# A change to a kernel

A Trainium2 kernel in raw Bass. Each change is traced through the code before it is run; then its result is given, and at the end why.

## The inputs

The reference program's inputs, by name, type and shape:

~~~text
L0_attn_x: float32 [4, 1024, 128]
L0_attn_time_decay: float32 [1, 1, 128]
L0_attn_time_first: float32 [1, 1, 128]
L0_attn_time_mix_k: float32 [1, 1, 128]
L0_attn_time_mix_v: float32 [1, 1, 128]
L0_attn_time_mix_r: float32 [1, 1, 128]
L0_attn_Wk: float32 [128, 128]
L0_attn_Wv: float32 [128, 128]
L0_attn_Wr: float32 [128, 128]
L0_attn_Wo: float32 [128, 128]
L0_ffn_w_gate: int32 [384, 128]
L0_ffn_w_up: int32 [384, 128]
L0_ffn_w_down: int32 [128, 384]
L1_attn_Wq: float32 [128, 128]
L1_attn_bq: float32 [128]
L1_attn_Wk: float32 [128, 128]
L1_attn_bk: float32 [128]
L1_attn_Wv: float32 [128, 128]
L1_attn_bv: float32 [128]
L1_attn_Wo: float32 [128, 128]
L1_attn_bo: float32 [128]
L1_ffn_ln_gamma: float32 [128]
L1_ffn_ln_beta: float32 [128]
L1_ffn_abel_w: float32 [128, 128]
L1_ffn_abel_b: float32 [128]
L1_ffn_moe_gate_w: float32 [128, 8]
L1_ffn_moe_gate_b: float32 [8]
L1_ffn_ew1: float32 [8, 128, 256]
L1_ffn_eb1: float32 [8, 256]
L1_ffn_ew2: float32 [8, 256, 128]
L1_ffn_eb2: float32 [8, 128]
L1_ffn_gens: float32 [3, 128, 128]
L1_ffn_gc_w: float32 [256, 1]
L1_ffn_gc_b: float32 [1]
~~~

## The kernel

This version passes the check below. Parts that the changes do not touch are left out, as marked.

~~~python
from contextlib import ExitStack
import concourse.bass as bass
from concourse import mybir
ALU = mybir.AluOpType
ACT = mybir.ActivationFunctionType
F32 = mybir.dt.float32
F16 = mybir.dt.float16
I32 = mybir.dt.int32
U32 = mybir.dt.uint32
AX = mybir.AxisListType
RMAX = bass.bass_isa.ReduceOp.max
P = 128
TILES = 4
CH = P * TILES
LN_EPS = 1e-5
FLOW_EPS = 1e-6
QSCALE = 1.0 / 127.0
# ... lines 18 to 20 left out
HEADS = 16
HD = P // HEADS
# ... lines 23 to 26 left out
    before = [v for v in range(u) if MM1_BANK[v] == MM1_BANK[u]]
# ... lines 28 to 30 left out
def after(eng, sem, count):
    if isinstance(count, int) and count <= 0:
        return
    eng.wait_ge(sem, count)
# ... lines 35 to 38 left out
class Chain:
    def __init__(self, eng, sem, per_chunk=0):
        self.eng, self.sem, self.per_chunk = eng, sem, per_chunk
        self.base = self.n = 0
    def at(self, chunk):
        self.base, self.n = self.per_chunk * chunk, 0
    def link(self, instruction, wait=None):
        instruction.then_inc(self.sem, 1)
        self.n += 1
        if wait:
            wait(self.eng, self.sem, self.base + self.n)
        else:
            self.eng.wait_ge(self.sem, self.base + self.n)
    def close(self):
        assert self.n == self.per_chunk, (self.n, self.per_chunk)
# ... lines 54 to 64 left out
    def take(self, dims, dt=F32, parts=P):
        n = 1
        for d in dims:
            n *= d
        words = n if dt != F16 else n // 2
        view = self.whole[0:parts, self.used:self.used + words]
        self.used += words
        assert self.used <= self.whole.shape[1], self.used
        if dt != F32:
            view = view.bitcast(dt)
        if len(dims) == 2:
            view = view.rearrange("p (a b) -> p a b", a=dims[0])
        if len(dims) == 3:
            view = view.rearrange("p (a b c) -> p a b c", a=dims[0], b=dims[1])
        return view
def macaron_kernel(nc, ins, out):
# ... lines 81 to 83 left out
    NT = TOK // P
# ... lines 85 to 91 left out
    with ctx:
        ctx.enter_context(nc.allow_non_contiguous_dma(reason="small vectors and permuted rows of weights"))
        def sb(name, shape, dt=F32):
            return ctx.enter_context(nc.sbuf_tensor(name, shape, dt))
        def sem(name):
            return ctx.enter_context(nc.semaphore(name))
        bank = [ctx.enter_context(nc.psum_tensor(f"bank{i}", [P, CH], F32)) for i in range(8)]
# ... lines 99 to 109 left out
        rstd = sb("rstd", [P, NT])
        nbias = sb("nbias", [P, NT])
# ... lines 112 to 140 left out
        ones = sb("ones", [1, P])
# ... lines 142 to 145 left out
        fw = sb("fw", [P, 4, P])
        WoR = sb("WoR", [P, HD, P])
        WvR = sb("WvR", [P, HD, P])
        bvR = sb("bvR", [P, HD])
        fb = sb("fb", [P, 2])
        bo = sb("bo", [1, P])
# ... lines 152 to 158 stand in the diff
        sm.wf = a.take([3, HB * P])
        sm.wa = a.take([4, P])
        sm.ew1 = a.take([NU, P])
        sm.ew2 = a.take([NU, P])
        sm.ab = a.take([P])
# ... lines 164 to 180 left out
        sm.R = a.take([P])
# ... lines 182 to 198 left out
        tm.xv = a.take([CH])
# ... lines 200 to 211 left out
        tm.den = a.take([CH])
        tm.lnd = a.take([CH])
# ... lines 214 to 220 left out
        mo.xn = a.take([CH])
# ... lines 222 to 242 left out
        mo.tg = a.take([CH])
        a = Arena(arena)
        fl = Buffers()
        fl.NRM = a.take([2, CH])
# ... lines 247 to 254 stand in the diff
        fl.Cq = a.take([CH])
        fl.Cks = a.take([CH])
# ... lines 257 to 272 stand in the diff
        fl.kv = a.take([2, CH])
        fl.S = a.take([HD, CH])
        fl.pd = a.take([4, CH])
        S0 = Semaphores()
# ... lines 277 to 323 left out
        LN.rstd = sem("norm_rstd")
# ... lines 325 to 344 left out
        TM.own = sem("mix_own")
        TM.xn = sem("mix_xn")
        TM.d = sem("mix_d")
        TM.xkvr = sem("mix_xkvr")
        TM.kv = sem("mix_kv")
# ... lines 350 to 355 left out
        TM.den = sem("mix_den")
# ... lines 357 to 364 left out
        MO.own = sem("moe_own")
        MO.xhi = sem("moe_xhi")
        MO.xlo = sem("moe_xlo")
        MO.xn = sem("moe_xn")
# ... lines 369 to 390 left out
        FL = Semaphores()
        FL.z = sem("flow_z")
        FL.tr = sem("flow_tr")
        FL.x = sem("flow_x")
        FL.own = sem("flow_own")
        FL.inv = sem("flow_inv")
        FL.xn = sem("flow_xn")
        FL.qk = sem("flow_qk")
        FL.sig = sem("flow_sig")
        FL.nqk = sem("flow_nqk")
# ... lines 401 to 407 stand in the diff
        FL.kv = sem("flow_kv")
        FL.s = sem("flow_s")
        FL.pd = sem("flow_pd")
        FL.out = sem("flow_out")
        N_CONST = 10
        N_MOE = 13
        N_FLOW = 4 + 2 + 1 + 2 * (2 * HD - 1)
        CREDIT = 1
        def wait_apart(eng, sem, count):
            eng.wait_ge(sem, count)
            eng.memset(spare[:, 0:1], 0.0)
        def stages(eng, ffn0, mixing, experts, flow):
# ... lines 420 to 424 left out
            eng.wait_ge(FF.x, NCH + CREDIT)
            mixing(TM, 0, 2)
            eng.wait_ge(TM.x, NCH + CREDIT)
            ffn0(FF, NCH, 3)
            eng.wait_ge(FF.x, 2 * NCH + CREDIT)
# ... lines 430 to 432 left out
            eng.wait_ge(FL.x, NCH + CREDIT)
# ... lines 434 to 440 left out
        def _(sp):
# ... lines 442 to 472 left out
            for dst, src in moe_loads:
                sp.dma_start(dst, src).then_inc(S0.w_moe, 16)
            for k, name in enumerate(("Wq", "Wk", "Wv", "Wo")):
                sp.dma_start(fw[:, k, :], ins[f"L1_attn_{name}"]).then_inc(S0.w_flow, 16)
# ... lines 477 to 494 left out
        def _(pool):
# ... lines 496 to 527 left out
            def norm(number, twice=False):
                def link(instruction):
                    norm_chain.link(instruction)
                pool.wait_ge(LN.var, number)
                for part in (slice(0, TILES), slice(TILES, NT)):
# ... lines 533 to 545 left out
                    pool.memset(pool_spare[:, :], 0.0).then_inc(LN.rstd, 1)
            def ffn0(S, first, number):
                norm(number)
                def step(i, p, lead, mid, lag):
                    if mid:
                        for j in range(HB):
                            u = HB * p + j
                            pool.wait_ge(S.hhi, HB * i + j + 1)
                            pool.tensor_tensor(f0.hlo[:, u, :], f0.h[:, u % 2, :], f0.hhi[:, u, :],
                                               ALU.subtract).then_inc(S.hlo, 1)
                pipeline(pool, first, NCH, step)
            def mixing(S, first, number):
                norm(number)
                pool.wait_ge(S.init, 1)
                def step(i, p, lead, mid, lag):
# ... lines 561 to 565 left out
                    if lead:
                        n = (1 - p) * CH
                        pool.wait_ge(S.xn, i + 2)
                        pool.tensor_tensor(tm.D, tm.XN[:, 1 + n:1 + n + CH], tm.XN[:, n:n + CH],
                                           ALU.subtract).then_inc(S.d, 1)
# ... lines 571 to 578 left out
            def experts(S, first, number):
                norm(number, twice=True)
                def step(i, p, lead, mid, lag):
                    def low(u):
                        pool.wait_ge(S.hhi, NU * i + u + 1)
                        pool.tensor_tensor(mo.hlo[:, u % 8, :], mo.hw[:, u % 4, :], mo.hhi[:, u % 8, :],
                                           ALU.subtract).then_inc(S.hlo, 1)
                    for u in range(NU):
                        if mid:
                            low(u)
                pipeline(pool, first, NCH, step)
            def flow(S, first, number):
                norm(number)
                pool.iota(fl.NRM.rearrange("p a n -> p (a n)"), [[1, 2 * CH]], base=1, channel_multiplier=0,
# ... lines 593 to 608 stand in the diff
        @block.scalar
        def _(act):
            A = act.activation
            def setup():
                act.wait_ge(S0.w_gens, 16)
                A(sm.Gabs, sm.G, ACT.Abs).then_inc(S0.gabs, 1)
                for k in range(3):
                    act.wait_ge(S0.trf, k + 1)
                    A(f0hi[:, k, :], bank[k][:, 0:HB * P], ACT.Copy).then_inc(S0.f0hi, 1)
                act.wait_ge(S0.trw, 1)
                A(waT[:, :, :].rearrange("p a b -> p (a b)"), bank[3][:, :], ACT.Copy).then_inc(S0.act, 1)
                A(wneg[:, :], tvec[:, 0:1], ACT.Exp).then_inc(S0.decay, 1)
                act.wait_ge(S0.gtp, 1)
                A(sm.GT.rearrange("p a b -> p (a b)"), bank[6][:, 0:NROT * P], ACT.Copy).then_inc(S0.gt, 1)
                act.wait_ge(S0.w_moe, 16 * N_MOE)
                A(ew1hi[:, :, :], sm.ew1, ACT.Copy, scale=WS).then_inc(S0.e1hi, 1)
                A(abhi[:, :], sm.ab, ACT.Copy, scale=WS).then_inc(S0.e1hi, 1)
                act.wait_ge(S0.rtp, 1)
                A(sm.rotT.rearrange("p a b -> p (a b)"), bank[7][:, 0:NROT * P], ACT.Copy).then_inc(S0.pair, 1)
                act.wait_ge(S0.mtp, 1)
                A(sm.MT, bank[6][:, 0:P], ACT.Copy).then_inc(S0.mt, 1)
                act.wait_ge(S0.rp, 1)
                A(sm.R, bank[7][:, 0:P], ACT.Copy).then_inc(S0.r, 1)
                act.wait_ge(S0.small, 1)
                for n in range(2):
                    A(sm.eb2T[:, n, :], bank[4][:, 0:E], ACT.Copy).then_inc(S0.eb2T, 1)
                for g in range(NU // TILES):
                    act.wait_ge(S0.ft, g + 1)
                    A(sm.blkT.rearrange("p a b -> p (a b)"), bank[0][:, :], ACT.Copy).then_inc(S0.fT, 1)
                    act.wait_ge(S0.fm, g + 1)
                    A(ew2hi[:, TILES * g:TILES * g + TILES, :].rearrange("p a b -> p (a b)"), bank[1][:, :],
                      ACT.Copy, scale=WS).then_inc(S0.fhi, 1)
                act.wait_ge(S0.fm, NU // TILES + 1)
                A(ebhi[:, :], bank[2][0:2 * E, 0:P], ACT.Copy, scale=WS).then_inc(S0.fhi, 1)
            def normalise(z, zp, c, sem, first, number, scale, bias, tiles=range(TILES)):
                if tiles[0] == 0 and isinstance(c, int) and c < first + 2:
                    act.wait_ge(LN.rstd, 2 * number - (c == first))
                for t in tiles:
                    tile = (c - first) * TILES + t
                    last = A(z[:, zp, t * P:(t + 1) * P], X[:, bass.ds((c - first) * CH + t * P, P)], ACT.Identity,
                             bias=bias[:, bass.ds(tile, 1)], scale=scale[:, bass.ds(tile, 1)])
                if tiles[-1] == TILES - 1:
                    last.then_inc(sem, 1)
            def ffn0(S, first, number):
                def step(i, p, lead, mid, lag):
                    def low(j):
                        act.wait_ge(S.h, HB * i + j + 1)
                        A(f0.hhi[:, HB * p + j, :], f0.h[:, (HB * p + j) % 2, :], ACT.Copy).then_inc(S.hhi, 1)
                    for j in range(HB):
                        if mid:
                            act.wait_ge(S.gu, HB * i + j + 1)
                            A(f0.sg[:, (HB * p + j) % 2, :], bank[1 + (HB * p + j) % 2][:, :], ACT.Silu,
                              scale=QSCALE).then_inc(S.sg, 1)
# ... lines 662 to 665 left out
                        if lag and j == 1:
                            act.wait_ge(S.down_mm, i)
                            A(f0.y, bank[5][:, :], ACT.Copy).then_inc(S.y, 1)
                    if lead:
                        act.wait_ge(S.tr, i + 2)
                        A(f0.xhi[:, 1 - p, :], bank[0][:, :], ACT.Copy).then_inc(S.xhi, 1)
# ... lines 672 to 674 left out
            def mixing(S, first, number):
                def step(i, p, lead, mid, lag):
                    if mid:
                        o = p * CH
                        act.wait_ge(S.args, 3 * i + 1)
                        A(tm.ex[:, 0, :], tm.arg[:, 0, :], ACT.Exp).then_inc(S.ex, 1)
                        act.wait_ge(S.args, 3 * i + 2)
                        A(tm.ex[:, 1, :], tm.arg[:, 1, :], ACT.Exp).then_inc(S.ex, 1)
                        act.wait_ge(S.args, 3 * i + 3)
                        A(tm.ex[:, 3, :], tm.arg[:, 3, :], ACT.Exp).then_inc(S.ex, 1)
                        act.wait_ge(S.arg3, i + 1)
                        A(tm.ex[:, 2, :], tm.arg[:, 2, :], ACT.Exp).then_inc(S.ex, 1)
                    if lead:
# ... lines 688 to 690 left out
                        A(tm.XN[:, n:n + CH], bank[0][:, :], ACT.Copy).then_inc(S.xn, 1)
                    if mid:
                        act.wait_ge(S.kv, 3 * i + 3)
                        A(tm.sr, bank[3 + 3 * p][:, :], ACT.Sigmoid).then_inc(S.sr, 1)
                        act.wait_ge(S.den, i + 1)
                        A(tm.lnd, tm.den, ACT.Ln).then_inc(S.dex, 1)
                        act.wait_ge(S.dex, 2 * i + 1)
                        A(tm.r0, tm.lnd, ACT.Exp, scale=-1.0).then_inc(S.dex, 1)
                pipeline(act, first, NCH, step)
            def experts(S, first, number):
                def step(i, p, lead, mid, lag):
                    def high(c, u):
                        act.wait_ge(S.hw, NU * c + u + 1)
                        after(act, S.mm2, NU * c + u - 7)
                        A(mo.hhi[:, u % 8, :], mo.hw[:, u % 4, :], ACT.Copy).then_inc(S.hhi, 1)
                    for u in range(NU):
                        if mid:
                            act.wait_ge(S.mm1, NU * i + u + 1)
                            after(act, S.hw, NU * i + u - 3)
                            A(mo.hf[:, u % 4, :], bank[MM1_BANK[u]][:, :], ACT.Gelu, scale=1.0 / WS,
                              bias=eb1[:, u:u + 1]).then_inc(S.gelu, 1)
                            if u:
# ... lines 713 to 719 stand in the diff
                        if lag and u == 9:
                            act.wait_ge(S.gate, i)
                            A(mo.tg, bank[6][:, :], ACT.Tanh, scale=0.5, bias=gcbh[:, :]).then_inc(S.tg, 1)
                        if lead and u == 10:
                            act.wait_ge(S.dtop, i + 2)
                            A(mo.th, mo.dtop, ACT.Tanh, scale=0.5).then_inc(S.th, 1)
                        if lead and u == NU - 1:
                            act.wait_ge(S.abel_mm, i + 2)
                            A(mo.ab[:, 1 - p, :], bank[6][:, :], ACT.Gelu, scale=1.0 / WS, bias=abel_b[:, :])\
                                .then_inc(S.abel, 1)
                    if mid:
                        high(i, NU - 1)
# ... lines 732 to 758 stand in the diff
        @block.vector
        def _(dve):
            TS, TT, STT = dve.tensor_scalar, dve.tensor_tensor, dve.scalar_tensor_tensor
            flat = "p a b -> p (a b)"
            def setup():
                chain = Chain(dve, S0.dve)
# ... lines 765 to 770 left out
                dve.tensor_reduce(sm.rowsum, sm.Gabs, AX.X, ALU.add).then_inc(S0.rowsum, 1)
                chain.link(dve.reciprocal(sm.cneg.rearrange(flat), sm.thr.rearrange(flat)))
                chain.link(TS(sm.cneg.rearrange(flat), sm.cneg.rearrange(flat), 0.5, -1.0, ALU.mult, ALU.add))
                for k in range(3):
                    dve.wait_ge(S0.f0hi, k + 1)
                    TT(f0lo[:, k, :], bank[k][:, 0:HB * P], f0hi[:, k, :], ALU.subtract).then_inc(S0.f0lo, 1)
# ... lines 777 to 780 left out
                chain.link(TT(sm.shrink, sm.active, sm.cneg, ALU.mult))
                chain.link(TS(sm.shrink, sm.shrink, 1.0, None, ALU.add))
# ... lines 783 to 790 left out
                for n, k in enumerate(range(TAYLOR - 1, 0, -1)):
                    dve.wait_ge(S0.hp, n + 1)
                    STT(out=sm.rot.rearrange(flat), in0=bank[6][:, 0:NROT * P], scalar=1.0 / k,
                        in1=sm.ident3.rearrange(flat), op0=ALU.mult, op1=ALU.add).then_inc(S0.rot, 1)
# ... lines 795 to 877 left out
            def mixing(S, first, number):
                variances(number)
                own = Chain(dve, S.own, 7)
# ... lines 881 to 940 left out
            def experts(S, first, number):
                variances(number)
                own = Chain(dve, S.own, 12)
                def step(i, p, lead, mid, lag):
                    n = 1 - p
                    for u in range(NU):
                        if lag and u == 4:
                            dve.wait_ge(S.mm2, NU * i)
                            STT(out=mo.dm, in0=bank[5][:, :], scalar=1.0 / WS, in1=mo.ab[:, n, :],
                                op0=ALU.mult, op1=ALU.subtract).then_inc(S.dm, 1)
# ... lines 951 to 956 left out
                        if lead and u == 6:
                            dve.wait_ge(S.xn, i + 2)
                            dve.tensor_copy(mo.xhi[:, n, :], mo.xn).then_inc(S.xhi, 1)
                            dve.wait_ge(S.xhi, i + 2)
                            TT(mo.xlo[:, n, :], mo.xn, mo.xhi[:, n, :], ALU.subtract).then_inc(S.xlo, 1)
                        if lead and u == 7:
                            dve.wait_ge(S.z, i + 2)
                            if isinstance(i, int) and i < first + 1:
                                dve.wait_ge(LN.rstd, 2 * number - (i + 1 == first))
# ... lines 966 to 977 left out
                        if lead and u == 8:
                            own.at(i + 1)
                            dve.wait_ge(S.logits, i + 2)
                            own.link(TT(mo.lgs, bank[7][:, 0:TILES * E].rearrange("p (t e) -> p t e", e=E),
                                        gate_b4[:, :, :], ALU.add), wait_apart)
# ... lines 983 to 985 left out
                            TT(mo.dtop.rearrange("p (t o) -> p t o", o=1), mo.top[:, :, 0:1], mo.top[:, :, 1:2],
                               ALU.subtract).then_inc(S.dtop, 1)
# ... lines 988 to 991 left out
                            for m in range(2):
                                own.link(TT(mo.eq[:, m, :, :], iota8[:, :, :],
                                            mo.topf[:, :, m:m + 1].to_broadcast([P, TILES, E]), ALU.is_equal))
                        if lead and u == 11:
                            dve.wait_ge(S.th, i + 2)
                            own.link(TS(mo.w12[:, 0, :], mo.th, 0.5, 0.5, ALU.mult, ALU.add))
                            own.link(TS(mo.w12[:, 1, :], mo.th, -0.5, 0.5, ALU.mult, ALU.add))
                            for m in range(2):
                                wm = mo.w12[:, m, :].rearrange("p (t o) -> p t o", o=1)
                                own.link(TT(mo.eq[:, m, :, :], mo.eq[:, m, :, :],
                                            wm.to_broadcast([P, TILES, E]), ALU.mult))
                            own.link(TT(mo.wd, mo.eq[:, 0, :, :], mo.eq[:, 1, :, :], ALU.add))
                            own.link(dve.tensor_copy(mo.wp[:, :, 0:E], mo.wd))
                            own.close()
                            TT(mo.wp[:, :, E:2 * E], mo.wd, mo.wp[:, :, 0:E], ALU.subtract).then_inc(S.wpair, 1)
                        if lag and u == 13:
# ... lines 1008 to 1013 left out
                        if lead and u == 13:
                            dve.wait_ge(S.wpT, i + 2)
                            dve.tensor_copy(mo.wT[:, n, :], bank[7][0:2 * E, 0:CH // 2].bitcast(F16))\
                               .then_inc(S.wT, 1)
# ... lines 1018 to 1024 stand in the diff
                for n, sem in enumerate((S.x, S.kv, S.out)):
                    dve.memset(spare[:, 1 + n:2 + n], 0.0).then_inc(sem, CREDIT)
                scan = dve.tensor_tensor_scan
                def running(buffer, values, p, start):
                    return scan(buffer, onecol[:, 0:1].to_broadcast([P, CH]), values,
# ... lines 1030 to 1093 stand in the diff
            setup()
            dve.wait_ge(S0.x_first, 16)
            dve.wait_ge(S0.x_rest, 16 * (NCH - 1))
            with dve.Fori(0, NCH) as c:
                tile_stats(c)
            stages(dve, ffn0, mixing, experts, flow)
        @block.tensor
        def _(pe):
            mm, tr = pe.matmul, pe.transpose
            def three(dst, whi, wlo, xhi, xlo, start=True, stop=True):
                mm(dst, whi, xhi, start=start, stop=False, skip_group_check=True)
                mm(dst, whi, xlo, start=False, stop=False, skip_group_check=True)
                return mm(dst, wlo, xhi, start=False, stop=stop, skip_group_check=True)
            def setup():
# ... lines 1108 to 1141 left out
                mm(bank[6][:, 0:P], sm.rot[:, 1, :], sm.rotT[:, 0, :], start=True, stop=True).then_inc(S0.mtp, 1)
                pe.wait_ge(S0.mt, 1)
                mm(bank[7][:, 0:P], sm.MT, sm.rot[:, 2, :], start=True, stop=True).then_inc(S0.rp, 1)
# ... lines 1145 to 1147 left out
                mm(bank[5][:, E:E + 1], ones[:, :], gcb[:, :], start=True, stop=True).then_inc(S0.small2, 1)
# ... lines 1149 to 1167 left out
            def ffn0(S, first, number):
                def step(i, p, lead, mid, lag):
# ... lines 1170 to 1190 left out
                    if lag:
                        pe.wait_ge(S.y, i)
                        after(pe, S.x, i - 1 + CREDIT)
                        for t in range(TILES):
                            tok = slice(t * P, (t + 1) * P)
# ... lines 1196 to 1198 left out
            def mixing(S, first, number):
                def step(i, p, lead, mid, lag):
                    if mid:
                        for m, x in enumerate((tm.xk, tm.xv, tm.xr)):
                            pe.wait_ge(S.xkvr, 3 * i + m + 1)
                            mm(bank[1 + 3 * p + m][:, :], waT[:, m, :], x, start=True, stop=True)\
                                .then_inc(S.kv, 1)
                    if lag:
                        pe.wait_ge(S.y, i)
                        after(pe, S.x, i - 1 + CREDIT)
                        for t in range(TILES):
                            tok = slice(t * P, (t + 1) * P)
# ... lines 1211 to 1215 left out
            def experts(S, first, number):
                def step(i, p, lead, mid, lag):
                    n = 1 - p
                    def second(c, cp, u):
                        pe.wait_ge(S.hlo, NU * c + u + 1)
                        if u == 0:
                            after(pe, S.dm, c)
                            mm(bank[5][:, :], ebhi[:, :], mo.wT[:, cp, :], start=True, stop=False,
                               skip_group_check=True)
                            mm(bank[5][:, :], eblo[:, :], mo.wT[:, cp, :], start=False, stop=False,
                               skip_group_check=True)
                        three(bank[5][:, :], ew2hi[:, u, :], ew2lo[:, u, :], mo.hhi[:, u % 8, :],
                              mo.hlo[:, u % 8, :], start=False, stop=(u == NU - 1)).then_inc(S.mm2, 1)
                    for u in range(NU):
                        if mid:
                            if u == 0:
                                pe.wait_ge(S.xlo, i + 1)
                            if u % EB == 0:
# ... lines 1234 to 1236 left out
                                after(pe, S.hw, NU * i + EB * (e - 1))
                                mm(bank[3 + e % 2][:, :], sel[:, e, :], mo.wT[:, p, :], start=True, stop=True)\
                                    .then_inc(S.wb, 1)
                            after(pe, S.gelu, NU * i + bank_free(u))
                            three(bank[MM1_BANK[u]][:, :], ew1hi[:, u, :], ew1lo[:, u, :], mo.xhi[:, p, :],
                                  mo.xlo[:, p, :]).then_inc(S.mm1, 1)
                        if lag and u < SKEW - 1:
                            for v in range(NU - SKEW + u, NU - SKEW + u + (2 if u == SKEW - 2 else 1)):
# ... lines 1245 to 1251 stand in the diff
                            pe.wait_ge(S.dm, i)
                            if lead:
                                pe.wait_ge(S.xn, i + 2)
                            mm(bank[6][:, :], gc12w[:, :], mo.ab[:, n, :], start=True, stop=False)
                            mm(bank[6][:, :], gc2w[:, :], mo.dm, start=False, stop=True).then_inc(S.gate, 1)
                        if lead and u == 7:
                            pe.wait_ge(S.xn, i + 2)
                            for t in range(TILES):
                                last = mm(bank[7][:, t * E:(t + 1) * E], mo.xn[:, t * P:(t + 1) * P], gate_w[:, :],
                                          start=True, stop=True)
                            last.then_inc(S.logits, 1)
                        if lag and u == 12:
                            pe.wait_ge(S.r, i)
                            for t in range(TILES):
                                tok = slice(t * P, (t + 1) * P)
                                last = tr(bank[6][:, tok], mo.r[:, tok], ident[:, :])
                            last.then_inc(S.rT, 1)
                        if lead and u == 13:
# ... lines 1270 to 1274 left out
                        if lead and u == NU - 1:
                            if lag:
                                pe.wait_ge(S.x, i)
                            pe.wait_ge(S.xlo, i + 2)
                            three(bank[6][:, :], abhi[:, :], ablo[:, :], mo.xhi[:, n, :], mo.xlo[:, n, :])\
                                .then_inc(S.abel_mm, 1)
# ... lines 1281 to 1331 stand in the diff
_INS = ["L0_attn_x", "L0_attn_time_decay", "L0_attn_time_first", "L0_attn_time_mix_k", "L0_attn_time_mix_v",
        "L0_attn_time_mix_r", "L0_attn_Wk", "L0_attn_Wv", "L0_attn_Wr", "L0_attn_Wo", "L0_ffn_w_gate",
        "L0_ffn_w_up", "L0_ffn_w_down", "L1_attn_Wq", "L1_attn_bq", "L1_attn_Wk", "L1_attn_bk", "L1_attn_Wv",
        "L1_attn_bv", "L1_attn_Wo", "L1_attn_bo", "L1_ffn_ln_gamma", "L1_ffn_ln_beta", "L1_ffn_abel_w",
# ... lines 1336 to 1353 left out
~~~

## The check

Each version is built for the chip and then run in the instruction-level simulator with its race detector on. The run must end, and the outputs must be finite and agree with the reference within bounds. A version can fail by a data race, a semaphore race, a deadlock, NaN or inf, wrong values, a read of memory that it has not written, or a refusal by the build. The simulator fills memory that was never written with NaN and refuses most reads of bytes that still belong to an earlier tile. The race detector takes semaphore waits and drains, with what follows from them, as order. Queue order serves between TensorE's matmuls and transposes, except in the row-tile case below; on another engine it does not order a compute instruction's write after an earlier compute instruction's read, whatever the distance. It also counts as data races, when nothing orders them, two engines on one PSUM bank and 32-partition quadrant, reads included; two matmuls from different row tiles of one tiling mode into one bank and quadrant; and two Pool instructions in which different Q7 cores both read or both write the same 16 partitions, the cores being counted from each operand's start partition. A wait on an engine's compute instruction covers its earlier compute instructions. Most reads of SBUF or PSUM bytes last written under another tensor's name are refused, padding included.

## Change 1, to the kernel above

~~~diff
--- before.py
+++ after.py
@@ -152,7 +152,7 @@
         blockones = sb("blockones", [P, P])
         zcol = sb("zcol", [P, 1])
         onecol = sb("onecol", [P, 1])
-        arena = sb("arena", [P, 27000])
+        arena = sb("arena", [P, 32500])
         a = Arena(arena)
         sm = Buffers()
         sm.wi = a.take([3, HB * P], I32)
@@ -247,8 +247,8 @@
         fl.INV = a.take([2, CH])
         fl.z = a.take([2, CH])
         fl.xn = a.take([2, CH])
-        fl.q = a.take([CH])
-        fl.k = a.take([CH])
+        fl.q = a.take([2, CH])
+        fl.k = a.take([2, CH])
         fl.NQ = a.take([CH])
         fl.NK = a.take([CH])
         fl.Ck = a.take([CH])
@@ -257,16 +257,16 @@
         fl.Cqs = a.take([CH])
         fl.Cc = a.take([CH])
         fl.pr = a.take([2, CH])
-        fl.lnd = a.take([2, CH])
-        fl.r = a.take([2, CH])
-        fl.t = a.take([CH])
-        fl.rd = a.take([2, CH])
-        fl.ks = a.take([CH])
+        fl.lnd = a.take([3, CH])
+        fl.r = a.take([3, CH])
+        fl.t = a.take([3, CH])
+        fl.xv = a.take([2, CH])
+        fl.rd = a.take([3, CH])
+        fl.ks = a.take([2, CH])
         fl.c = a.take([2, CH])
         fl.sa = a.take([CH])
         fl.cs = a.take([CH])
-        fl.rc = a.take([CH])
-        fl.m1 = a.take([CH])
+        fl.csnk = a.take([CH])
         fl.kc = a.take([2, CH])
         fl.qr = a.take([CH])
         fl.qq = a.take([2, CH])
@@ -401,7 +401,15 @@
         FL.pr = sem("flow_pr")
         FL.den = sem("flow_den")
         FL.lnr = sem("flow_lnr")
-        FL.sa_cs = sem("flow_sa_cs")
+        FL.sa = sem("flow_sa")
+        FL.cs = sem("flow_cs")
+        FL.cc = sem("flow_cc")
+        FL.lnc = sem("flow_lnc")
+        FL.rd = sem("flow_rd")
+        FL.qr = sem("flow_qr")
+        FL.qq = sem("flow_qq")
+        FL.csnk = sem("flow_csnk")
+        FL.xv = sem("flow_xv")
         FL.c12 = sem("flow_c12")
         FL.kcqq = sem("flow_kcqq")
         FL.v = sem("flow_v")
@@ -593,16 +601,33 @@
                           allow_small_or_imprecise_dtypes=True).then_inc(S0.nrm, 1)
                 pool.wait_ge(S0.nrm, 1)
                 def step(i, p, lead, mid, lag):
-                    if mid:
-                        pool.wait_ge(S.sig, 2 * i + 2)
-                        pool.tensor_tensor(fl.NK, fl.k, fl.NRM[:, p, :], ALU.mult).then_inc(S.nqk, 1)
-                        pool.tensor_tensor(fl.NQ, fl.q, fl.NRM[:, p, :], ALU.mult).then_inc(S.nqk, 1)
-                    for o in range(HD):
-                        if lag:
+                    def weigh(*turns):
+                        for o in turns if lag else ():
                             pool.wait_ge(S.s, HD * (i - 1) + o + 1)
                             after(pool, S.out, HD * (i - 1) + max(o - 3, 0) + CREDIT)
                             pool.tensor_tensor(fl.pd[:, o % 4, :], fl.S[:, o, :], fl.qq[:, 1 - p, :],
                                                ALU.mult).then_inc(S.pd, 1)
+                    if mid:
+                        pool.wait_ge(S.sig, 2 * i + 2)
+                        after(pool, S.csnk, i)
+                        pool.tensor_tensor(fl.NK, fl.k[:, p, :], fl.NRM[:, p, :], ALU.mult).then_inc(S.nqk, 1)
+                        pool.tensor_tensor(fl.NQ, fl.q[:, p, :], fl.NRM[:, p, :], ALU.mult).then_inc(S.nqk, 1)
+                    if lag:
+                        pool.wait_ge(S.qq, i)
+                    weigh(0, 1, 2)
+                    if mid:
+                        pool.wait_ge(S.rd, 2 * i + 1)
+                        pool.tensor_tensor(fl.qr, fl.q[:, p, :], fl.rd[:, 0, :], ALU.mult).then_inc(S.qr, 1)
+                    weigh(3)
+                    if mid:
+                        pool.wait_ge(S.cs, i + 1)
+                        pool.tensor_tensor(fl.csnk, fl.cs, fl.NK, ALU.mult).then_inc(S.csnk, 1)
+                    weigh(4)
+                    if mid:
+                        pool.wait_ge(S.sa, i + 1)
+                        pool.wait_ge(S.qr, i + 1)
+                        pool.tensor_tensor(fl.qq[:, p, :], fl.qr, fl.sa, ALU.mult).then_inc(S.qq, 1)
+                    weigh(5, 6, 7)
                 pipeline(pool, first, NCH, step)
             setup()
             stages(pool, ffn0, mixing, experts, flow)
@@ -713,7 +738,7 @@
                                 high(i, u - 1)
                         if lead and u < TILES:
                             normalise(mo.z2, 1 - p, i + 1, S.z, first, number, rr, nbias2, [u])
-                        if lead and u == 5:
+                        if lead and u == 6:
                             act.wait_ge(S.tr, i + 2)
                             A(mo.xn, bank[6][:, :], ACT.Identity, scale=gamma[:, :], bias=beta[:, :])\
                                 .then_inc(S.xn, 1)
@@ -732,27 +757,34 @@
                 pipeline(act, first, NCH, step)
             def flow(S, first, number):
                 def step(i, p, lead, mid, lag):
-                    if mid:
-                        for n, dst in enumerate((fl.q, fl.k)):
-                            act.wait_ge(S.qk, 2 * i + n + 1)
-                            after(act, S.kcqq, 2 * i)
-                            A(dst, bank[1 + n][:, :], ACT.Sigmoid, bias=fb[:, n:n + 1]).then_inc(S.sig, 1)
-                        for n in range(2):
-                            act.wait_ge(S.den, 4 * i + n + 1)
-                            A(fl.lnd[:, n, :], bank[3 + n][:, :], ACT.Ln).then_inc(S.lnr, 1)
-                        for n in range(2):
-                            act.wait_ge(S.lnr, 4 * i + n + 1)
-                            A(fl.r[:, n, :], fl.lnd[:, n, :], ACT.Exp, scale=-1.0).then_inc(S.lnr, 1)
+                    n = 1 - p
                     if lead:
-                        normalise(fl.z, 1 - p, i + 1, S.z, first, number, rstd, nbias)
+                        normalise(fl.z, n, i + 1, S.z, first, number, rstd, nbias)
                         act.wait_ge(S.tr, i + 2)
-                        after(act, S.v, HD * i)
-                        A(fl.xn[:, 1 - p, :], bank[0][:, :], ACT.Copy).then_inc(S.xn, 1)
+                        after(act, S.xv, i)
+                        A(fl.xn[:, n, :], bank[0][:, :], ACT.Copy).then_inc(S.xn, 1)
+                    if mid:
+                        act.preload_act_table_set("natural_log_exp_and_others")
+                        for m in range(2):
+                            act.wait_ge(S.den, 4 * i + m + 1)
+                            A(fl.lnd[:, m, :], bank[3 + m][:, :], ACT.Ln).then_inc(S.lnr, 1)
+                        for m in range(2):
+                            act.wait_ge(S.lnr, 4 * i + m + 1)
+                            A(fl.r[:, m, :], fl.lnd[:, m, :], ACT.Exp, scale=-1.0).then_inc(S.lnr, 1)
+                        A(fl.xv[:, p, :], fl.xn[:, p, :], ACT.Copy).then_inc(S.xv, 1)
                     if mid:
                         act.wait_ge(S.c12, 2 * i + 1)
-                        A(fl.sa, fl.c[:, 0, :], ACT.Sigmoid, scale=-1.0).then_inc(S.sa_cs, 1)
+                        A(fl.cs, fl.c[:, 1, :], ACT.Exp, scale=-1.0).then_inc(S.cs, 1)
+                        act.wait_ge(S.cc, i + 1)
+                        A(fl.lnd[:, 2, :], fl.Cc, ACT.Ln).then_inc(S.lnc, 1)
+                        act.wait_ge(S.lnc, 2 * i + 1)
+                        A(fl.r[:, 2, :], fl.lnd[:, 2, :], ACT.Exp, scale=-1.0).then_inc(S.lnc, 1)
                         act.wait_ge(S.c12, 2 * i + 2)
-                        A(fl.cs, fl.c[:, 1, :], ACT.Exp, scale=-1.0).then_inc(S.sa_cs, 1)
+                        A(fl.sa, fl.c[:, 0, :], ACT.Sigmoid, scale=-1.0).then_inc(S.sa, 1)
+                    if lead:
+                        for m, dst in enumerate((fl.q, fl.k)):
+                            act.wait_ge(S.qk, 2 * i + m + 3)
+                            A(dst[:, n, :], bank[1 + m][:, :], ACT.Sigmoid, bias=fb[:, m:m + 1]).then_inc(S.sig, 1)
                 pipeline(act, first, NCH, step)
             setup()
             stages(act, ffn0, mixing, experts, flow)
@@ -1018,7 +1050,7 @@
                 pipeline(dve, first, NCH, step)
             def flow(S, first, number):
                 variances(number)
-                own = Chain(dve, S.own, 13)
+                own = Chain(dve, S.own, 8)
                 dve.wait_ge(S0.nrm, 1)
                 dve.reciprocal(fl.INV, fl.NRM).then_inc(S.inv, 1)
                 dve.wait_ge(S.inv, 1)
@@ -1030,64 +1062,65 @@
                                 buffer[:, CH - 1:CH] if p else start, ALU.mult, ALU.add)
                 def step(i, p, lead, mid, lag):
                     n = 1 - p
-                    def turn(o):
-                        g = HD * (i - 1) + o
-                        if o == 0:
-                            dve.wait_ge(S.kcqq, 2 * i)
-                        dve.wait_ge(S.v, g + 1)
-                        STT(out=fl.kv[:, o % 2, :], in0=bank[5 + o % 2][:, :], scalar=bvR[:, o:o + 1],
-                            in1=fl.kc[:, n, :], op0=ALU.add, op1=ALU.mult).then_inc(S.kv, 1)
-                        dve.wait_ge(S.kv, g + 1 + CREDIT)
-                        scan(fl.S[:, o, :], onecol[:, 0:1].to_broadcast([P, CH]), fl.kv[:, o % 2, :],
-                             fl.S[:, o, CH - 1:CH] if n else 0.0, ALU.mult, ALU.add).then_inc(S.s, 1)
+                    def turn(*turns):
+                        for o in turns if lag else ():
+                            g = HD * (i - 1) + o
+                            dve.wait_ge(S.v, g + 1)
+                            STT(out=fl.kv[:, o % 2, :], in0=bank[5 + o % 2][:, :], scalar=bvR[:, o:o + 1],
+                                in1=fl.kc[:, n, :], op0=ALU.add, op1=ALU.mult).then_inc(S.kv, 1)
+                            dve.wait_ge(S.kv, g + 1 + CREDIT)
+                            scan(fl.S[:, o, :], onecol[:, 0:1].to_broadcast([P, CH]), fl.kv[:, o % 2, :],
+                                 fl.S[:, o, CH - 1:CH] if n else 0.0, ALU.mult, ALU.add).then_inc(S.s, 1)
+                    def newton(m):
+                        return STT(out=fl.rd[:, m, :], in0=fl.t[:, m, :], scalar=2.0, in1=fl.r[:, m, :],
+                                   op0=ALU.subtract, op1=ALU.mult)
                     if lag:
-                        turn(0)
-                        turn(1)
+                        dve.wait_ge(S.kcqq, i)
                     if mid:
                         own.at(i)
                         dve.wait_ge(S.sig, 2 * i + 2)
-                        running(fl.Ck, fl.k, p, FLOW_EPS)
-                        own.link(running(fl.Cq, fl.q, p, FLOW_EPS))
-                        STT(out=fl.pr[:, 0, :], in0=fl.q, scalar=FLOW_EPS, in1=fl.Ck, op0=ALU.add,
+                        running(fl.Ck, fl.k[:, p, :], p, FLOW_EPS)
+                        own.link(running(fl.Cq, fl.q[:, p, :], p, FLOW_EPS))
+                        STT(out=fl.pr[:, 0, :], in0=fl.q[:, p, :], scalar=FLOW_EPS, in1=fl.Ck, op0=ALU.add,
                             op1=ALU.mult).then_inc(S.pr, 1)
-                        STT(out=fl.pr[:, 1, :], in0=fl.k, scalar=FLOW_EPS, in1=fl.Cq, op0=ALU.add,
+                        STT(out=fl.pr[:, 1, :], in0=fl.k[:, p, :], scalar=FLOW_EPS, in1=fl.Cq, op0=ALU.add,
                             op1=ALU.mult).then_inc(S.pr, 1)
+                    turn(0, 1, 2)
                     if mid:
                         for m in range(2):
                             dve.wait_ge(S.lnr, 4 * i + 3 + m)
-                            own.link(TT(fl.t, bank[3 + m][:, :], fl.r[:, m, :], ALU.mult))
-                            own.link(STT(out=fl.rd[:, m, :], in0=fl.t, scalar=2.0, in1=fl.r[:, m, :],
-                                         op0=ALU.subtract, op1=ALU.mult))
+                            last = TT(fl.t[:, m, :], bank[3 + m][:, :], fl.r[:, m, :], ALU.mult)
+                        own.link(last)
+                        for m in range(2):
+                            newton(m).then_inc(S.rd, 1)
                         dve.wait_ge(S.nqk, 2 * i + 2)
+                        dve.wait_ge(S.rd, 2 * i + 2)
                         for m, (nx, cum) in enumerate(((fl.NK, fl.Cks), (fl.NQ, fl.Cqs))):
-                            own.link(TT(fl.ks, nx, fl.rd[:, 1 - m, :], ALU.mult))
-                            own.link(running(cum, fl.ks, p, -FLOW_EPS))
+                            own.link(TT(fl.ks[:, m, :], nx, fl.rd[:, 1 - m, :], ALU.mult))
+                            own.link(running(cum, fl.ks[:, m, :], p, -FLOW_EPS))
                         for m, (x, cum) in enumerate(((fl.q, fl.Cks), (fl.k, fl.Cqs))):
-                            STT(out=fl.pr[:, m, :], in0=x, scalar=FLOW_EPS, in1=cum, op0=ALU.add,
+                            STT(out=fl.pr[:, m, :], in0=x[:, p, :], scalar=FLOW_EPS, in1=cum, op0=ALU.add,
                                 op1=ALU.mult).then_inc(S.pr, 1)
-                    if lag:
-                        turn(2)
-                        turn(3)
-                    if mid:
-                        for m in range(2):
+                    turn(3)
+                    if mid:
+                        for m in (1, 0):
                             dve.wait_ge(S.den, 4 * i + 3 + m)
                             TT(fl.c[:, m, :], bank[3 + m][:, :], fl.INV[:, p, :], ALU.mult).then_inc(S.c12, 1)
+                    turn(4)
+                    if mid:
+                        dve.wait_ge(S.cs, i + 1)
+                        running(fl.Cc, fl.cs, p, 0.0).then_inc(S.cc, 1)
+                    turn(5)
+                    if mid:
+                        dve.wait_ge(S.lnc, 2 * i + 2)
+                        dve.wait_ge(S.cc, i + 1)
+                        own.link(TT(fl.t[:, 2, :], fl.Cc, fl.r[:, 2, :], ALU.mult))
+                        own.link(newton(2))
+                        dve.wait_ge(S.csnk, i + 1)
+                        TT(fl.kc[:, p, :], fl.csnk, fl.rd[:, 2, :], ALU.mult).then_inc(S.kcqq, 1)
+                        own.close()
+                    turn(6, 7)
                     if lag:
-                        turn(4)
-                        turn(5)
-                    if mid:
-                        dve.wait_ge(S.sa_cs, 2 * i + 2)
-                        own.link(running(fl.Cc, fl.cs, p, 0.0))
-                        own.link(dve.reciprocal(fl.rc, fl.Cc))
-                        own.link(TT(fl.m1, fl.cs, fl.rc, ALU.mult))
-                        own.link(TT(fl.qr, fl.q, fl.rd[:, 0, :], ALU.mult))
-                        TT(fl.kc[:, p, :], fl.m1, fl.NK, ALU.mult).then_inc(S.kcqq, 1)
-                        STT(out=fl.qq[:, p, :], in0=fl.qr, scalar=-1.0, in1=fl.sa, op0=ALU.mult, op1=ALU.mult)\
-                            .then_inc(S.kcqq, 1)
-                        own.close()
-                    if lag:
-                        turn(6)
-                        turn(7)
                         dve.wait_ge(S.out, HD * i + CREDIT)
                         finish_x(i - 1, first, bank[7][:, :], 1.0, S.x, i + CREDIT)
                 pipeline(dve, first, NCH, step)
@@ -1245,7 +1278,7 @@
                                 second(i - 1, n, v)
                         if mid and u >= SKEW:
                             second(i, p, u - SKEW)
-                        if lead and u == 4:
+                        if lead and u == 5:
                             after(pe, S.abel, i + 1)
                             turn_chunk(mo.z2, n, S.z, i + 2, S.tr, 6)
                         if lag and u == 8:
@@ -1281,51 +1314,53 @@
                 pipeline(pe, first, NCH, step)
             def flow(S, first, number):
                 def step(i, p, lead, mid, lag):
-                    def turned_v(o):
-                        after(pe, S.kv, HD * (i - 1) + max(o - 1, 0) + CREDIT)
-                        mm(bank[5 + o % 2][:, :], WvR[:, o, :], fl.xn[:, 1 - p, :], start=True, stop=True)\
-                            .then_inc(S.v, 1)
-                    def project(o):
-                        pe.wait_ge(S.pd, HD * (i - 1) + o + 1)
-                        if o == 0:
-                            after(pe, S.x, i - 1 + CREDIT)
-                        for t in range(TILES):
-                            tok = slice(t * P, (t + 1) * P)
+                    def turned_v(*turns):
+                        for o in turns if lag else ():
+                            after(pe, S.kv, HD * (i - 1) + max(o - 1, 0) + CREDIT)
+                            mm(bank[5 + o % 2][:, :], WvR[:, o, :], fl.xv[:, 1 - p, :], start=True, stop=True)\
+                                .then_inc(S.v, 1)
+                    def project(*turns):
+                        for o in turns if lag else ():
+                            pe.wait_ge(S.pd, HD * (i - 1) + o + 1)
                             if o == 0:
-                                mm(bank[7][:, tok], ones[:, :], bo[:, :], start=(t == 0), stop=False,
-                                   skip_group_check=True)
-                            last = mm(bank[7][:, tok], fl.pd[:, o % 4, tok], WoR[:, o, :], start=False,
-                                      stop=(o == HD - 1), skip_group_check=True)
-                        last.then_inc(S.out, 1)
-                    def sums(first, count):
+                                after(pe, S.x, i - 1 + CREDIT)
+                            for t in range(TILES):
+                                tok = slice(t * P, (t + 1) * P)
+                                if o == 0:
+                                    mm(bank[7][:, tok], ones[:, :], bo[:, :], start=(t == 0), stop=False,
+                                       skip_group_check=True)
+                                last = mm(bank[7][:, tok], fl.pd[:, o % 4, tok], WoR[:, o, :], start=False,
+                                          stop=(o == HD - 1), skip_group_check=True)
+                            last.then_inc(S.out, 1)
+                    def sums(count):
                         for m in range(2):
                             pe.wait_ge(S.pr, count + m)
                             mm(bank[3 + m][:, :], blockones[:, :], fl.pr[:, m, :], start=True, stop=True)\
                                 .then_inc(S.den, 1)
                     if lag:
-                        turned_v(0)
-                        turned_v(1)
-                    if mid:
-                        pe.wait_ge(S.xn, i + 1)
-                        after(pe, S.sig, 2 * i)
-                        for m in range(2):
-                            mm(bank[1 + m][:, :], fw[:, m, :], fl.xn[:, p, :], start=True, stop=True)\
-                                .then_inc(S.qk, 1)
-                        sums(0, 4 * i + 1)
-                    if lag:
-                        for o in (2, 3):
-                            turned_v(o)
-                        project(0)
+                        pe.wait_ge(S.xv, i)
+                    turned_v(0, 1)
+                    if mid:
+                        sums(4 * i + 1)
+                    turned_v(2)
                     if lead:
                         turn_chunk(fl.z, 1 - p, S.z, i + 2, S.tr)
-                    if mid:
-                        sums(1, 4 * i + 3)
-                    if lag:
-                        for o in range(4, HD):
-                            turned_v(o)
-                            project(o - 3)
-                        for o in range(HD - 3, HD):
-                            project(o)
+                    turned_v(3, 4)
+                    project(0)
+                    if lead:
+                        pe.wait_ge(S.xn, i + 2)
+                        for m in range(2):
+                            mm(bank[1 + m][:, :], fw[:, m, :], fl.xn[:, 1 - p, :], start=True, stop=True)\
+                                .then_inc(S.qk, 1)
+                    project(1)
+                    if mid:
+                        sums(4 * i + 3)
+                    turned_v(5)
+                    project(2)
+                    turned_v(6)
+                    project(3)
+                    turned_v(7)
+                    project(4, 5, 6, 7)
                 pipeline(pe, first, NCH, step)
             setup()
             stages(pe, ffn0, mixing, experts, flow)
~~~

### Trace

1. Hunks in order.
- `arena` goes from 27000 to 32500 words.
- `fl.q`, `fl.k`, `fl.ks` double. `fl.lnd`, `fl.r`, `fl.t`, `fl.rd` get three slots. `fl.xv` and `fl.csnk` are new; `fl.rc`, `fl.m1` go.
- `sa_cs` is replaced by `sa`, `cs`, `cc`, `lnc`, `rd`, `qr`, `qq`, `csnk`, `xv`.
- Pool flow: `weigh` turns interleaved with NK, NQ, qr, csnk, qq.
- ACT experts: xn moves from u 5 to 6. ACT flow: lead first, table preload, xv copy, Ln/Exp of Cc, sigmoids in the lead.
- DVE flow: chain of 8, new turn order, Newton for three reciprocals.
- PE experts: turn_chunk moves from u 4 to 5. PE flow: xv wait, qk in the lead, new order.

2. Arena. Flow takes, in units of CH: NRM, INV, z, xn 8; q, k 4; NQ, NK, Ck, Cq, Cks, Cqs, Cc 7; pr 2; lnd, r, t 9; xv 2; rd 3; ks 2; c 2; sa, cs, csnk 3; kc 2; qr 1; qq 2; kv 2; S 8; pd 4. The sum is 61, so 31232 words against 32500. The assert holds. The arena is 130000 bytes per partition; the other tensors are partly left out, so no total can be formed.

3. Chain count. Links per chunk: Cq 1, `own.link(last)` 2, two ks and two running 6, t2 7, `newton(2)` 8. `own.close()` sees 8 and `at(i)` bases at 8i. It agrees.

4. Signs. `newton` gives (den·r − 2)·r = −1/den. qr = q·rd0 is negative, and qq = qr·sa is negative where the old code multiplied by −1. kc = csnk·rd2 is negative as well, so S is the old S negated and pd = S·qq has its old sign again. c[0] and c[1] keep their old formulas. The loop `for m in (1, 0)` makes c12 = 2i+1 mean c[1], which ACT reads for cs, and 2i+2 mean c[0], read for sa. Values agree.

5. Experts. Does the move hang or expose bank 6? PE at u=5 waits z i+2, posted by ACT at u=3, and abel i+1. ACT waits for tr at u=6, after its mm1 wait for u=6, which PE issues after the turn. DVE at u=6 and PE at u=7 wait xn i+2; the gate matmul on bank 6 at u=8 waits xn when lead. ACT reaches xn needing hw only up to u=5. No cycle in the printed lines.

6. Prologue, i=−1, lead only. ACT writes z, waits tr 1, writes xn (1). PE waits xn 1 and issues qk 1 and 2. ACT waits qk 2(−1)+m+3 = 1, 2, and posts sig 1, 2. Step 0 waits sig 2 on DVE and Pool. At i=1 the wait is 4, posted in step 0. Last lead is i=NCH−2, giving 2·NCH, which mid NCH−1 needs.

7. xn and xv. Can xn[n] be overwritten too early? Its chunk i−1 readers are the xv copy, closed by `after(act, S.xv, i)`, and qk, whose count ACT waited on in step i−2. The xv copy reads xn chunk i on ACT itself: xn went to PE, PE's qk came back to ACT, so it is ordered. xv[p] overwrites chunk i−2, read by turned_v in step i−1; ACT's wait on den 4i+1 covers PE's earlier matmuls. turned_v waits xv i, exactly chunk i−1's copy.

8. ACT's other buffers at step i. lnd, r: den 4i+1 stands behind pr 4i+1, hence behind all DVE work of step i−1, which waited lnr 4i and lnc 2i. cs: c12 2i+1 is behind DVE's csnk wait of i−1, covering Pool's read. sa: Pool's qq(i−1) read precedes NK and NQ of step i; DVE waits nqk 2i+2 before c12. q[n], k[n]: the same chain covers Pool's qr(i−1) and DVE's reads. Banks 1, 2: PE waits the next xn, which follows sig.

9. DVE writes. rd[0] is overwritten by newton(0) while Pool's qr(i−1) might still read it? The nqk wait comes only later, but DVE waited csnk i in step i−1 and Pool issued that after qr; covered. t[0] has no increment, yet `own.link(last)` covers it. c[0]: sig 2i+2 follows ACT's sa(i−1). Cc: cc i+1 and lnc 2i+2 were waited, so both the carry and ACT's Ln are closed. rd[2]: its reader kc(i−1) is closed by the kcqq i wait. kc[p]: old readers passed their kv waits. S[o]: finish_x waited out, which follows pd.

10. Pool. NK: `after(pool, S.csnk, i)` closes its own read; DVE's ks is behind sig. csnk reads the NK that Pool wrote: cs i+1 follows c12, which follows DVE's nqk wait. The csnk buffer's old reader kc(i−1) is also behind c12. qr: `pool.wait_ge(S.qq, i)` closes qq(i−1). qq[p]: weigh(0) waits out 8(i−1)+1, so all of chunk i−2's pd reads are done. weigh(7) waits 8(i−1)+5, project 3 plus the credit: slot 3 is free.

11. PSUM. Banks 3, 4: the first sums follow pr 4i+1 (DVE's c reads of i−1 done); the second follow pr 4i+3, behind lnr and the t multiplies. DVE's t read starts at lnr 4i+3, after both Ln reads. Bank 0: z i+2 follows ACT's previous xn. Banks 5, 6: v2 waits kv 8(i−1)+2, STT 0 with the credit. No two engines meet.

12. Deadlock, middle step. PE's v0, v1, sums need only pr; v2 needs STT 0; tr needs z. ACT gets tr, then den, posting lnr. DVE has done turns 0 to 2 and proceeds to pr 4i+3. PE does v3, v4 (STT 2), project 0, qk (xn posted), project 1, sums. DVE does turn 3, c, turn 4; ACT posts cs; DVE posts cc; v5 needs STT 3; ACT posts lnc; Pool's csnk needs s3 and cs. v6 needs STT 4, v7 STT 5, both before DVE's turn 6. weigh(4) needs project 0. Every wait is fed by earlier work. The tail step (lag only) needs xv NCH, kcqq NCH, qq NCH, all posted.

13. The builder call `act.preload_act_table_set(...)` is new. The set holds exp and ln by the Trainium skill's page "ScalarE: Activation LUTs"; whether the builder takes the call is not settled here. All new Pool operands lie in SBUF; each DVE instruction has one PSUM input at most.

14. No fault was found. The riskiest access is newton(0) overwriting rd[0] against Pool's qr, closed by `dve.wait_ge(S.csnk, i + 1)` one step earlier. What remains is the unseen SBUF total and the preload call. The forecast is a pass.

Verdict before the run: it passes the check (chance of passing: 85 in 100).

### Result

The version passed the check.

## Why change 1 passed

A near version failed with a data race:

~~~text
RaceCondition: Single-core race (core 0)
READ(arena) without proper synchronization with prior op WRITE(arena) which is Pool instruction #295, but this READ is only synchronized with Pool instructions through #294.
Prior Instruction I-687 :  PL TensorTensor wait:S[flow_qr]>=1 out=[dt.float32@arena_set+22016:[[31500, 128], [1, 512]]] in=[dt.float32@arena_set+21504:[[31500, 128], [1, 512]], dt.float32@arena_set+18944:[[31500, 128], [1, 512]]] op=AluOpType.mult  update:S[flow_qq]++1
[cut]
~~~

From that version to this one (the hunks that bear on the fault; 7 others are left out):

~~~diff
--- before.py
+++ after.py
@@ -609,7 +611,8 @@
                         pool.wait_ge(S.sig, 2 * i + 2)
                         after(pool, S.csnk, i)
-                        after(pool, S.kcqq, i)
                         pool.tensor_tensor(fl.NK, fl.k[:, p, :], fl.NRM[:, p, :], ALU.mult).then_inc(S.nqk, 1)
                         pool.tensor_tensor(fl.NQ, fl.q[:, p, :], fl.NRM[:, p, :], ALU.mult).then_inc(S.nqk, 1)
+                    if lag:
+                        pool.wait_ge(S.qq, i)
                     weigh(0, 1, 2)
                     if mid:
~~~

The easiest place to break is Pool reading its own result. `weigh(0, 1, 2)` in step i reads `fl.qq[:, 1 - p, :]`, which Pool's last `mid` multiply of step i-1 wrote. `pool.wait_ge(S.qq, i)`, placed before it, waits for exactly that write.

The near version had `after(pool, S.kcqq, i)` instead. DVE posts `kcqq` after `dve.wait_ge(S.csnk, i + 1)`, so that wait reaches Pool only through `csnk`. The `fl.qq` write is Pool's next instruction: in step 0, `weigh` issues nothing between them.

The message fits. The write waits `flow_qr` >= 1, increments `flow_qq` and is #295. Its output offset 22016 is 43 × 512, slot 0 of `fl.qq` in that layout; the read was covered only through #294, likely `csnk`. The reader is cut; likely it is `weigh(0)` of step 1. The deciding rule comes from the message and the check: on Pool, queue order does not make an earlier write visible to a later read.

Dropping the `kcqq` wait is safe for `fl.NK` and `fl.NQ`. DVE's reads precede `c12`, which ACT awaits before posting the next `sig`, and `after(pool, S.csnk, i)` covers Pool's own read. The same `qq` wait also closes the rewrite of `fl.qr`.

On a chip. No chip run of this version is shown, and a pass in the simulator leaves that open.

The trace in hindsight. The forecast was right. Steps 7 to 11 decided it by tracing buffer reuse. Step 10 quotes the key line but credits it only with `fl.qr`: "closes qq(i−1)". The read of `fl.qq` in `weigh(0)`, where the near version raced, was never tested, and step 14 names `rd[0]` as riskiest.

Step 12 is false in "PE's v0, v1, sums need only pr": `turned_v(0, 1)` also needs `xv` i and `kv` 8(i-1)+1, both posted by step i-1 work, so no cycle follows.

Step 5 rests on left-out DVE lines of `experts`. The pass settles the doubts on the SBUF total and the `preload_act_table_set` call in the build, and shows no deadlock from the move in step 5.

To carry over. When work moves onto Pool and a later Pool instruction reads its result, check that a wait or an explicit drain covers that very instruction; a count returned by another engine reaches no further than the last Pool instruction which that engine had awaited, itself or through other engines.
